# A change to a kernel

A Trainium2 kernel in raw Bass. Each change is traced through the code before it is run; then its result is given, and at the end why.

## The inputs

The reference program's inputs, by name, type and shape:

~~~text
x: float32 [2, 2048, 512]
ctx_1024: float32 [2, 128, 512]
mask_BxS2_ik0: int32 [2, 128]
g_xattn: float32 [1]
g_ffn: float32 [1]
L0_xattn_w_q: float32 [512, 512]
L0_xattn_w_kv: float32 [512, 1024]
L0_xattn_w_proj: float32 [512, 512]
L0_xattn_b_proj: float32 [512]
L0_xattn_g_x: float32 [512]
L0_xattn_b_x: float32 [512]
L0_xattn_g_kv: float32 [512]
L0_xattn_b_kv: float32 [512]
L0_ffn_ln_gamma: float32 [512]
L0_ffn_ln_beta: float32 [512]
L0_ffn_fc1_q: int32 [512, 2048]
L0_ffn_fc1_scales: float32 [4, 2048]
L0_ffn_fc1_bias: float32 [2048]
L0_ffn_fc2_q: int32 [2048, 512]
L0_ffn_fc2_scales: float32 [16, 512]
L0_ffn_fc2_bias: float32 [512]
~~~

## The kernel

This version passes the check below. Parts that the changes do not touch are left out, as marked.

~~~python
from contextlib import ExitStack
import numpy as np
import concourse.bass as bass
from concourse import mybir
F32 = mybir.dt.float32
F32R = mybir.dt.float32r
F16 = mybir.dt.float16
BF16 = mybir.dt.bfloat16
I32 = mybir.dt.int32
ALU = mybir.AluOpType
ACT = mybir.ActivationFunctionType
AX = mybir.AxisListType
P = 128
HEAD = 32
HG = P // HEAD
# ... lines 16 to 18 left out
def after(eng, semaphore, count):
    if not isinstance(count, int) or count > 0:
        eng.wait_ge(semaphore, count)
def build(nc, x, ctx, mask, g_xattn, g_ffn, w_q, w_kv, w_proj, b_proj, g_x, b_x, g_kv, b_kv,
          ln_gamma, ln_beta, fc1_q, fc1_scales, fc1_bias, fc2_q, fc2_scales, fc2_bias, out):
    B, S, D = x.shape
    KEYS = ctx.shape[1]
    F = fc1_q.shape[1]
    KB = D // P
# ... lines 28 to 30 left out
    SCALE = HEAD ** -0.5
# ... lines 32 to 40 left out
    with ExitStack() as whole:
# ... lines 42 to 52 left out
        pool_pause, act_pause = sb("pool_pause", [P, 1], F32), sb("act_pause", [P, 1], F32)
# ... lines 54 to 62 left out
        ones16 = sb("ones16", [P, HEAD], BF16)
        maxima = [sb(f"maxima{n}", [P, TT, HG], F32) for n in range(2)]
        GROUP = 4
        w1_loaded, w2_loaded = ([whole.enter_context(nc.semaphore(f"w{w}_loaded{n}")) for n in range(FB // GROUP)]
                                for w in (1, 2))
        x1_stored = [whole.enter_context(nc.semaphore(f"x1_stored{n}")) for n in range(2)]
# ... lines 69 to 122 left out
        def load_w1(eng, n):
# ... lines 124 to 126 left out
        def load_w2(eng, n):
            blocks = slice(GROUP * n, GROUP * (n + 1))
            eng.dma_start(q2_raw[:, blocks, :], fc2_q.rearrange("(f p) d -> p f d", p=P)[:, blocks, :]).then_inc(w2_loaded[n], 16)
            eng.dma_start(s2_raw[:, blocks, :], fc2_scales[blocks, :].partition_broadcast(P)).then_inc(w2_loaded[n], 16)
        with ExitStack() as attn:
# ... lines 132 to 139 left out
            k_pack = ab("k_pack", [P, HG, KB, B * KEYS], F32R)
# ... lines 141 to 143 left out
def split_product(nc, out, stationary, moving, blocks=None):
    n = len(stationary)
    for k in blocks or range(n):
# ... lines 147 to 151 left out
def attention(nc, env):
    g = env.get
    eps, pause, pool_pause, x1_stored = g("eps"), g("pause"), g("pool_pause"), g("x1_stored")
    (wq_hi, wq_lo, wp_hi, wp_lo, k_hi, k_pack, v_parts, fill_col, ones16, bp_rows, max_row, ident, expo,
     gx_c, bx_c, gkv_c, bkv_c, x_chunks, x_tiles, x1_tiles, ctx, mask, cols, gates, half_gate, b2_rows) = (g(n) for n in (
         "wq_hi", "wq_lo", "wp_hi", "wp_lo", "k_hi", "k_pack", "v_parts", "fill_col", "ones16", "bp_rows",
         "max_row", "ident", "expo", "gx_c", "bx_c", "gkv_c", "bkv_c", "x_chunks", "x_tiles", "x1_tiles", "ctx", "mask",
         "cols", "gates", "half_gate", "b2_rows"))
    B, D, KB, FB, TT, KEYS, NCHUNK, SCALE = (g(n) for n in ("B", "D", "KB", "FB", "TT", "KEYS", "NCHUNK", "SCALE"))
# ... lines 161 to 166 left out
    UNITS = NCHUNK * KB
    PER = 2 * KB
# ... lines 169 to 171 left out
    PACK = 3 * HEAD + 1
    with ExitStack() as scope:
# ... lines 174 to 202 left out
        inv_den, den_t = sb("inv_den", [P, CHUNK], F32), sb("den_t", [P, CHUNK // HEAD, HEAD], F32)
# ... lines 204 to 209 left out
        inv_t = sb("inv_t", [P, CHUNK // HEAD, 1], F32)
# ... lines 211 to 219 left out
        (vec_loaded, ctx_loaded, mask_loaded, gate_loaded, wk_loaded, wv_loaded, wq_loaded, wp_loaded, bias_loaded, ident_ready,
         pool_step, dve_step, vec_t, cols_ready, tanh_ready, ctx_stats, ctx_rstd, ctx_normed, ctx_turned, ctx_t_ready,
         k_done, k_taken, minus_ones, v_done, wq_hi_ready, wq_lo_ready, wp_hi_ready, wp_lo_ready, bias_scaled,
         fill_ready, k_top_ready, k_rest_ready, k_hi_loaded, k_pack_loaded, v_first, v_rest_ready, v_second, v_ready,
         wp_scaled, setup_over) = (sem(n) for n in (
             "vec_loaded", "ctx_loaded", "mask_loaded", "gate_loaded", "wk_loaded", "wv_loaded", "wq_loaded", "wp_loaded",
             "bias_loaded", "ident_ready", "pool_step", "dve_step", "vec_t", "cols_ready", "tanh_ready", "ctx_stats",
             "ctx_rstd", "ctx_normed", "ctx_turned", "ctx_t_ready", "k_done", "k_taken", "minus_ones", "v_done",
             "wq_hi_ready", "wq_lo_ready", "wp_hi_ready", "wp_lo_ready", "bias_scaled", "fill_ready", "k_top_ready",
             "k_rest_ready", "k_hi_loaded", "k_pack_loaded", "v_first", "v_rest_ready", "v_second", "v_ready", "wp_scaled",
             "setup_over"))
# ... lines 231 to 233 left out
        (stats_some, stats_ready, ln_step, rstd_ready, norm_ready, xt_turned, xt_f_ready, xt_hi_ready, xt_lo_ready,
         q_done, q_hi_ready, q_lo_ready, max_done, max_taken, max_turned, max_row_ready, s_done,
         p_f_ready, p_hi_ready, p_lo_dve, p_lo_pool, pv_done, den_turned, den_inv_t, den_inv, o_f_ready, o_hi_ready, o_lo_ready,
         proj_done, x1_ready, res_biased) = (sem(n) for n in (
             "stats_some", "stats_ready", "ln_step", "rstd_ready", "norm_ready", "xt_turned", "xt_f_ready",
             "xt_hi_ready", "xt_lo_ready", "q_done", "q_hi_ready", "q_lo_ready", "max_done",
             "max_taken", "max_turned", "max_row_ready", "s_done", "p_f_ready", "p_hi_ready", "p_lo_dve",
             "p_lo_pool", "pv_done", "den_turned", "den_inv_t", "den_inv", "o_f_ready", "o_hi_ready", "o_lo_ready", "proj_done", "x1_ready",
             "res_biased"))
        def real(i, k, n):
            return not isinstance(i, int) or 0 <= PER * i + k < n
        def before_in_slot(i, k):
            return PER // 2 * i + k // 2
        def head_rows(j):
            return slice(HEAD * j, HEAD * (j + 1))
        def every_step(eng, step, setup):
            for k in range(FIRST, PER):
                if k in setup:
                    setup[k]()
                step(0, k)
            with eng.Fori(1, LOOPS - 1) as i:
                for k in range(PER):
                    step(i, k)
            for k in range(LAST - PER * (LOOPS - 1)):
                step(LOOPS - 1, k)
        def load_vectors(eng, which):
            for n in which:
                v, at = vectors[n], n * KB
                eng.dma_start(vec_rows[at:at + v.shape[0] // P, :], v.rearrange("(n p) -> n p", p=P)).then_inc(vec_loaded, 16)
        def proj_bank(i, k):
            return ps_qm if not real(i, k + KB, UNITS) and k % 2 else ps_xp
        block = scope.enter_context(nc.Block())
        @block.sync
        def _(sp):
            def load_x(i, c):
                if real(i, KB * c, UNITS + KB):
                    n = 2 * i + c
                    source = x_chunks[c % 2, i + c // 2, :, :, :] if real(i, KB * c, UNITS) else x1_chunks[0, 0, :, :, :]
                    if not real(i, KB * c, UNITS):
                        for stored in x1_stored:
                            sp.wait_ge(stored, 16 * TT // 2)
                    sp.lower_val(source.offset * 4)
# ... lines 276 to 284 stand in the diff
                    load_x(i, k // KB + 3)
# ... lines 286 to 303 stand in the diff
                    target = x1_tiles[c % 2, i + c // 2, t, :, :]
                    sp.lower_val(target.offset * 4)
                    after(sp, x1_ready, PER * i + tile + 1)
                    sp.dma_start(target, x1_out[t % 2][:, :]).then_inc(x1_stored[t % 2], 16)
                if real(i, k + 1, UNITS):
                    pack_maxima(i, k + 1)
                if real(i, k + 2, UNITS):
                    pack_queries(i, k + 2)
            def pack_maxima(i, k):
                v = PER * i + k
                sp.lower_val(v + 1)
                after(sp, max_row_ready, v + 1)
                for j in range(HG):
                    sp.dma_start(q_pack[k % 2][3 * HEAD:PACK, j, :].bitcast(F32),
                                 max_row[k % 2][j:j + 1, :].bitcast(F32)).then_inc(max_packed[k % 2], 16)
            def pack_queries(i, k):
                v = PER * i + k
                sp.lower_val(v + 1)
                sp.lower_val(HG * (v - 1))
                after(sp, q_hi_ready, v + 1)
                after(sp, q_lo_ready, v + 1)
                after(sp, s_done, HG * (v - 1))
                for n, part in enumerate((q_hi, q_lo, q_hi)):
                    for j in range(HG):
                        sp.dma_start(q_pack[k % 2][head_rows(n), j, :].bitcast(F32), part[k % 2][head_rows(j), :].bitcast(F32)
                                     ).then_inc(q_packed[k % 2], 16)
            def pack_keys():
                sp.wait_ge(k_top_ready, 1)
                for j in range(HG):
                    at = head_rows(j)
                    sp.dma_start(k_hi[at, :, :, j, :].bitcast(F32), k_top[at, :, :].bitcast(F32).rearrange("p m (b k) -> p m b k", b=B)
                                 ).then_inc(k_hi_loaded, 16)
                    for n in range(2):
                        sp.dma_start(k_pack[head_rows(n), j, :, :].bitcast(F32), k_top[at, :, :].bitcast(F32)
                                     ).then_inc(k_pack_loaded, 16)
                sp.wait_ge(k_rest_ready, 1)
                for j in range(HG):
                    sp.dma_start(k_pack[head_rows(2), j, :, :].bitcast(F32), k_rest[head_rows(j), :, :].bitcast(F32)
# ... lines 342 to 354 left out
            for k in range(FIRST, LAST):
                if k in setup:
                    setup[k]()
                step(0, k)
        @block.tensor
        def _(pe):
            def queries(i, k, blocks):
                v, c, m = PER * i + k, (k // KB) % 2, k % KB
                if 0 in blocks:
# ... lines 364 to 367 left out
                last = split_product(nc, ps_qm[:, :], [(wq_hi[:, n, block], wq_lo[:, n, block]) for n in range(KB)],
                                     [(xt_hi[c][:, n, :], xt_lo[c][:, n, :]) for n in range(KB)], blocks)
                if KB - 1 in blocks:
                    last.then_inc(q_done, 1)
# ... lines 372 to 387 left out
            def scores(i, k, j):
# ... lines 389 to 393 left out
                nc.tensor.matmul(ps_s[j % 2][:, :], k_pack[0:PACK, j, m, b * KEYS:(b + 1) * KEYS], q_pack[k % 2][0:PACK, j, :],
                                 start=True, stop=True).then_inc(s_done, 1)
            def weighted_values(i, k):
                v, b, m = PER * i + k, (k // KB) % 2, k % KB
                after(pe, p_hi_ready, HG * (v + 1))
                after(pe, p_lo_dve, HG // 2 * (v + 1))
                after(pe, p_lo_pool, HG // 2 * (v + 1))
                after(pe, o_f_ready, v)
                terms = [(v_parts[0], p_hi), (v_parts[1], p_hi), (v_parts[2], p_hi), (v_parts[0], p_lo), (v_parts[1], p_lo)]
                for n, (part, probs) in enumerate(terms):
                    for j in range(HG):
                        h = HG * m + j
                        nc.tensor.matmul(ps_o[HEAD * j:HEAD * (j + 1), :], part[:, b, h * HEAD:(h + 1) * HEAD], probs[j][:, :],
                                         start=(n == 0), stop=(n == len(terms) - 1))
                for n, probs in enumerate((p_hi, p_lo)):
                    for j in range(HG):
                        last = nc.tensor.matmul(ps_den[HEAD * j:HEAD * (j + 1), :], ones16[:, :], probs[j][:, :],
# ... lines 411 to 420 left out
            def project(i, k, blocks):
                tile, c, t = PER * i + k, (k // KB) % 2, k % KB
                chunk = 2 * i + k // KB
                after(pe, o_hi_ready, KB * chunk + max(blocks) + 1)
                after(pe, o_lo_ready, KB * chunk + max(blocks) + 1)
                if 0 in blocks:
                    after(pe, x1_ready, tile if real(i, k + KB - 1, UNITS) else tile - 1)
                    turned = tile + 5 + AHEAD + 1
                    after(pe, xt_f_ready, min(turned, UNITS + KB) if isinstance(i, int) else turned)
                tokens = slice(t * P, (t + 1) * P)
                last = split_product(nc, proj_bank(i, k)[:, :], [(o_hi[c][:, n, tokens], o_lo[c][:, n, tokens]) for n in range(KB)],
                                     [(wp_hi[:, n, :], wp_lo[:, n, :]) for n in range(KB)], blocks)
                if KB - 1 in blocks:
                    last.then_inc(proj_done, 1)
            def step(i, k):
# ... lines 436 to 451 left out
                    scores(i, k, 0)
                    scores(i, k, 1)
                if real(i, k - 5, UNITS) and not real(i, k - 5 + KB, UNITS):
                    if k % 2:
                        for blocks in (first, second):
                            project(i, k - 5, blocks)
                            project(i, k - 4, blocks)
                    return
                if real(i, k - 5, UNITS):
                    project(i, k - 5, first)
                if real(i, k, UNITS):
                    scores(i, k, 2)
                if real(i, k - 5, UNITS):
                    project(i, k - 5, second)
                if real(i, k, UNITS):
                    scores(i, k, 3)
            def turn_context():
                pe.wait_ge(ident_ready, 1)
                pe.wait_ge(vec_loaded, 16 * len(vectors))
                nc.tensor.transpose(ps_cols[:, 0:NV], vec_rows[:, :], ident[0:NV, 0:NV]).then_inc(vec_t, 1)
                pe.wait_ge(ctx_normed, 1)
                for k in range(KB):
                    if k >= 2:
                        pe.wait_ge(ctx_t_ready, k - 1)
                    for b in range(B):
                        last = nc.tensor.transpose(ps_ctx[k % 2][:, b * KEYS:(b + 1) * KEYS], ctx_sb[:, b, k * P:(k + 1) * P],
                                                   ident[:, :])
                    last.then_inc(ctx_turned, 1)
                pe.wait_ge(ctx_t_ready, KB)
            def keys(m):
                pe.wait_ge(wk_loaded, 16)
                for k in range(KB):
                    last = nc.tensor.matmul(ps_k[m][:, 0:B * KEYS], wkv[:, k, m * P:(m + 1) * P], ctx_t[:, k, :],
# ... lines 485 to 491 stand in the diff
                pe.wait_ge(wv_loaded, 16)
                pe.wait_ge(cols_ready, 1)
                for b in range(B):
                    if b == 1:
                        pe.wait_ge(k_taken, 3)
                    for k in range(KB):
                        last = nc.tensor.matmul(ps_v[b][:, :], ctx_t[:, k, b * KEYS:(b + 1) * KEYS], wkv[:, k, D:2 * D],
# ... lines 499 to 504 stand in the diff
                pe.wait_ge(minus_ones, 1)
            def first_values():
# ... lines 507 to 513 stand in the diff
        @block.scalar
        def _(act):
            def take_queries(i, k):
                v = PER * i + k
                after(act, q_done, v + 1)
                after(act, q_packed[k % 2], 16 * 3 * HG * before_in_slot(i, k))
                nc.scalar.activation(q_hi[k % 2][:, :], ps_qm[:, :], ACT.Identity, scale=SCALE).then_inc(q_hi_ready, 1)
            def probabilities(i, k, j):
                v, b = PER * i + k, (k // KB) % 2
                if isinstance(i, int) and v == 0 and j == 0:
                    act.wait_ge(fill_ready, 1)
                    act.wait_ge(setup_over, 2)
                after(act, s_done, HG * v + j + 1)
                after(act, p_lo_dve if j < HG // 2 else p_lo_pool, HG // 2 * (v - 1) + j % (HG // 2) + 1)
                nc.scalar.activation(p_f[j][:, :], ps_s[j % 2][:, :], ACT.Exp, bias=fill_col[:, b:b + 1]).then_inc(p_f_ready, 1)
                after(act, pv_done, v)
                nc.scalar.activation(p_hi[j][:, :], ps_s[j % 2][:, :], ACT.Exp, bias=fill_col[:, b:b + 1]).then_inc(p_hi_ready, 1)
            def take_x(i, k):
                job, n = PER * i + k, k % KB
                gain, shift = (gx_c, bx_c) if real(i, k, UNITS) else (lng_c, lnb_c)
                after(act, xt_turned, job + 1)
                after(act, q_done, KB * (2 * i + k // KB - 1))
                nc.scalar.activation(xt_hi[k // KB % 2][:, n, :], ps_xp[:, :], ACT.Identity, bias=shift[:, n:n + 1],
                                     scale=gain[:, n:n + 1]).then_inc(xt_hi_ready, 1)
                after(act, xt_lo_ready, job - 1)
                nc.scalar.activation(xt_f[n % 2][:, :], ps_xp[:, :], ACT.Identity, bias=shift[:, n:n + 1],
                                     scale=gain[:, n:n + 1]).then_inc(xt_f_ready, 1)
            def take_maxima(i, k):
                v = PER * i + k
                after(act, max_turned, v + 1)
                after(act, max_packed[k % 2], 16 * HG * before_in_slot(i, k))
                nc.scalar.copy(max_row[k % 2][:, :], ps_max[1][0:HG, :]).then_inc(max_row_ready, 1)
            def outputs_hi(i, k):
                v, c, m = PER * i + k, (k // KB) % 2, k % KB
# ... lines 548 to 551 left out
            def step(i, k):
# ... lines 553 to 563 left out
                if isinstance(i, int):
                    last_steps(PER * i + k)
            def small_loads():
                load_vectors(act, range(5, len(vectors)))
                act.dma_start(gates[:, 0:1], g("g_xattn").partition_broadcast(P)).then_inc(gate_loaded, 16)
                act.dma_start(gates[:, 1:2], g("g_ffn").partition_broadcast(P)).then_inc(gate_loaded, 16)
                act.dma_start(mask_rows[:, :], mask.rearrange("b k -> (b k)").partition_broadcast(P)).then_inc(mask_loaded, 16)
                for b in range(B):
                    act.dma_start(mask_col[:, b:b + 1], mask[b, :].rearrange("(k a) -> k a", a=1)).then_inc(mask_loaded, 16)
                act.wait_ge(gate_loaded, 32)
                nc.scalar.activation(gates[:, :], gates[:, :], ACT.Tanh).then_inc(tanh_ready, 1)
                act.wait_ge(tanh_ready, 1)
                nc.scalar.mul(half_gate[:, :], gates[:, 1:2], 0.5).then_inc(tanh_ready, 1)
                act.wait_ge(cols_ready, 1)
                for k in range(KB):
                    act.wait_ge(ctx_turned, k + 1)
                    nc.scalar.activation(ctx_t[:, k, :], ps_ctx[k % 2][:, 0:B * KEYS], ACT.Identity,
                                         bias=bkv_c[:, k:k + 1], scale=gkv_c[:, k:k + 1]).then_inc(ctx_t_ready, 1)
            def query_weights():
                act.wait_ge(wq_loaded, 16)
                nc.scalar.copy(wq_hi[:, :, :], wq_raw[:, :, :]).then_inc(wq_hi_ready, 1)
            def projection_weights():
                act.wait_ge(wp_loaded, 16)
                nc.scalar.activation(wp_raw[:, :, :], wp_raw[:, :, :], ACT.Identity, scale=gates[:, 0:1]).then_inc(wp_scaled, 1)
                act.wait_ge(wp_scaled, 1)
                nc.scalar.copy(wp_hi[:, :, :], wp_raw[:, :, :]).then_inc(wp_hi_ready, 1)
                act.wait_ge(bias_loaded, 32)
                nc.scalar.activation(bp_rows[:, :], bp_rows[:, :], ACT.Identity, scale=gates[:, 0:1]).then_inc(bias_scaled, 1)
                nc.scalar.activation(b2_rows[:, :], b2_rows[:, :], ACT.Identity, scale=half_gate[:, :])
            def values_first_part():
                for b in range(B):
                    act.wait_ge(v_done, b + 1)
                    nc.scalar.copy(v_parts[0][:, b, :], ps_v[b][:, :]).then_inc(v_first, 1)
            def values_second_part():
                for b in range(B):
# ... lines 599 to 604 stand in the diff
                                   0: values_second_part})
        @block.vector
        def _(dve):
            def take_max(i, k, tiles):
                v = PER * i + k
                after(dve, max_turned, v - 1)
                for t in tiles:
                    after(dve, max_done, TT * v + t + 1)
                    nc.vector.reduce_max(maxima[k % 2][:, t, :], ps_max[t % 2][:, :].rearrange("p (j n) -> p j n", j=HG),
                                         AX.X).then_inc(max_taken, 1)
            def queries_lo(i, k):
                v = PER * i + k
                after(dve, q_hi_ready, v + 1)
                after(dve, q_packed[k % 2], 16 * 3 * HG * before_in_slot(i, k))
                nc.vector.scalar_tensor_tensor(out=q_lo[k % 2][:, :], in0=ps_qm[:, :], scalar=SCALE,
                                               in1=q_hi[k % 2][:, :].bitcast(F32), op0=ALU.mult, op1=ALU.subtract
                                               ).then_inc(q_lo_ready, 1)
            def invert_sums(i, k):
                v = PER * i + k
                after(dve, pv_done, v + 1)
                nc.vector.transpose(den_t[:, :, :], ps_den[:, :]).then_inc(den_turned, 1)
                after(dve, den_turned, v + 1)
                nc.vector.reciprocal(inv_t[:, :, :], den_t[:, :, 0:1]).then_inc(den_inv_t, 1)
                after(dve, den_inv_t, v + 1)
                after(dve, o_f_ready, v)
                nc.vector.transpose(inv_den[:, :], inv_t[:, :, :].to_broadcast([P, CHUNK // HEAD, HEAD])).then_inc(den_inv, 1)
            def normalise(i, k):
                v = PER * i + k
                after(dve, o_hi_ready, v - 1)
                after(dve, o_lo_ready, v - 1)
                after(dve, den_inv, v + 1)
                nc.vector.tensor_tensor(o_f[k % 2][:, :], ps_o[:, :], inv_den[:, :], ALU.mult).then_inc(o_f_ready, 1)
            def probabilities_lo(i, k, j):
                v = PER * i + k
                if isinstance(i, int) and v == 0 and j == 0:
                    dve.wait_ge(setup_over, 2)
                after(dve, p_f_ready, HG * v + j + 1)
                after(dve, p_hi_ready, HG * v + j + 1)
                nc.vector.tensor_tensor(p_lo[j][:, :], p_f[j][:, :], p_hi[j][:, :], ALU.subtract).then_inc(p_lo_dve, 1)
# ... lines 644 to 646 left out
                after(dve, res_biased, tile + 1)
                if real(i, k - 2, UNITS):
                    after(dve, x1_stored[k % 2], 8 * (tile - k % 2))
                nc.vector.tensor_tensor(x1_out[k % 2][:, :], proj_bank(i, k)[:, :], x_res[k % 2][:, :], ALU.add).then_inc(x1_ready, 1)
            def row_stats(i, c):
                if not real(i, KB * c, UNITS + KB):
                    return
                chunk = 2 * i + c
                after(dve, x_loaded, 16 * (chunk + 1))
                for t in range(TT):
                    nc.vector.bn_stats(stats[:, t, :], x_in[:, t, :]).then_inc(stats_some, 1)
                after(dve, rstd_ready, chunk)
                after(dve, stats_some, TT * (chunk + 1))
                nc.vector.memset(pause[:, :], 0.0)
                for t in range(TT):
                    last = nc.vector.bn_aggr(mean_var[:, t, :], stats[:, t, :])
                last.then_inc(stats_ready, 1)
            def normalise_rows(i, c):
                if not real(i, KB * c, UNITS + KB):
                    return
                chunk = 2 * i + c
                after(dve, rstd_ready, chunk + 1)
                after(dve, stats_ready, chunk + 1)
                after(dve, xt_turned, KB * chunk)
                for t in range(TT):
                    nc.vector.tensor_scalar(x_norm[:, t, :], x_in[:, t, :], mean_var[:, t, 0:1], ln_r[:, t:t + 1],
                                            ALU.subtract, ALU.mult).then_inc(norm_ready, 1)
            def step(i, k):
                if real(i, k + 1, UNITS):
                    take_max(i, k + 1, (0, 1))
                if real(i, k - 6, UNITS):
                    add_residual(i, k - 6)
                if real(i, k + 1, UNITS):
# ... lines 680 to 686 stand in the diff
                if real(i, k - 1, UNITS):
                    invert_sums(i, k - 1)
                if real(i, k, UNITS):
                    probabilities_lo(i, k, 0)
                    probabilities_lo(i, k, 1)
                if real(i, k - 1, UNITS):
                    normalise(i, k - 1)
                if isinstance(i, int):
                    last_steps(PER * i + k)
            done = [0]
            def link(ins):
                done[0] += 1
                ins.then_inc(dve_step, 1)
                dve.wait_ge(dve_step, done[0])
            def context_rows():
                nc.vector.memset(k_hi[:, :, :, :, :].bitcast(F32), 0.0)
                dve.wait_ge(ctx_loaded, 16)
                for b in range(B):
                    last = nc.vector.bn_stats(ctx_bn[:, b, :], ctx_sb[:, b, :])
                link(last)
                for b in range(B):
                    last = nc.vector.bn_aggr(ctx_mv[:, b, :], ctx_bn[:, b, :])
                last.then_inc(ctx_stats, 1)
                dve.wait_ge(ctx_rstd, 1)
                for b in range(B):
                    last = nc.vector.tensor_scalar(ctx_sb[:, b, :], ctx_sb[:, b, :], ctx_mv[:, b, 0:1], ctx_r[:, b:b + 1],
                                                   ALU.subtract, ALU.mult)
                last.then_inc(ctx_normed, 1)
                dve.wait_ge(vec_t, 1)
                nc.vector.tensor_copy(cols[:, :], ps_cols[:, 0:NV]).then_inc(cols_ready, 1)
            def masks():
                dve.wait_ge(mask_loaded, 16 * (1 + B))
                nc.vector.tensor_scalar(masked[:, :], mask_rows[:, :], 0.0, None, ALU.is_equal)
# ... lines 720 to 726 left out
            def key_parts():
                dve.wait_ge(wq_hi_ready, 1)
                half = slice(0, KB // 2)
                nc.vector.tensor_tensor(wq_lo[:, half, :], wq_raw[:, half, :], wq_hi[:, half, :].bitcast(F32),
                                        ALU.subtract).then_inc(wq_lo_ready, 1)
                for m in range(KB):
                    dve.wait_ge(k_done, m + 1)
                    last = nc.vector.tensor_tensor(k_full[:, m, :], ps_k[m][:, 0:B * KEYS], valid[:, :], ALU.mult)
                    last.then_inc(k_taken, 1)
            def key_means():
                dve.wait_ge(k_taken, KB)
                link(nc.vector.reduce_sum(k_sum[:, :, :], k_full[:, :, :].rearrange("p m (b k) -> p m b k", b=B), AX.X))
                for b in range(B):
                    last = nc.vector.tensor_scalar(k_mean[:, :, b], k_sum[:, :, b], inv_divisor[:, b:b + 1], None, ALU.mult)
                link(last)
                for m in range(KB):
                    for b in range(B):
                        keys = slice(b * KEYS, (b + 1) * KEYS)
                        last = nc.vector.scalar_tensor_tensor(
                            out=k_full[:, m, keys], in0=masked[:, keys], scalar=k_mean[:, m, b:b + 1],
                            in1=k_full[:, m, keys], op0=ALU.mult, op1=ALU.add)
                link(last)
                nc.vector.tensor_copy(k_top[:, :, :], k_full[:, :, :]).then_inc(k_top_ready, 1)
                dve.wait_ge(k_top_ready, 1)
                nc.vector.tensor_tensor(k_rest[:, :, :], k_full[:, :, :], k_top[:, :, :].bitcast(F32), ALU.subtract).then_inc(k_rest_ready, 1)
            def value_parts():
                for b in range(B):
                    dve.wait_ge(v_first, b + 1)
                    nc.vector.tensor_tensor(v_rest[:, b, :], ps_v[b][:, :], v_parts[0][:, b, :], ALU.subtract).then_inc(v_rest_ready, 1)
                for b in range(B):
                    dve.wait_ge(v_second, b + 1)
                    last = nc.vector.tensor_tensor(v_parts[2][:, b, :], v_rest[:, b, :], v_parts[1][:, b, :], ALU.subtract)
                last.then_inc(v_ready, 1)
                nc.vector.memset(pause[:, :], 0.0).then_inc(setup_over, 1)
            def last_steps(u):
# ... lines 762 to 768 stand in the diff
                tile = PER * i + k
                after(pool, res_loaded[k % 2], 8 * (tile - k % 2) + 16)
                nc.gpsimd.tensor_tensor(x_res[k % 2][:, :], x_res[k % 2][:, :], bp_rows[:, :], ALU.add).then_inc(res_biased, 1)
            def outputs_lo(i, k):
                v, c, m = PER * i + k, (k // KB) % 2, k % KB
                after(pool, o_hi_ready, v + 1)
                if m == 0:
                    after(pool, proj_done, KB * (2 * i + k // KB - 1))
                nc.gpsimd.tensor_tensor(o_lo[c][:, m, :], o_f[k % 2][:, :], o_hi[c][:, m, :].bitcast(F32),
                                        ALU.subtract).then_inc(o_lo_ready, 1)
            def x_lo(i, k):
                c, n, chunk = k // KB, k % KB, 2 * i + k // KB
                after(pool, xt_f_ready, PER * i + k + 1)
                after(pool, q_done, KB * (chunk - 1))
                nc.gpsimd.tensor_tensor(xt_lo[c % 2][:, n, :], xt_f[n % 2][:, :], xt_hi[c % 2][:, n, :].bitcast(F32),
                                        ALU.subtract).then_inc(xt_lo_ready, 1)
            def probabilities_lo(i, k, j):
                v = PER * i + k
                if isinstance(i, int) and v == 0 and j == 2:
                    pool.wait_ge(setup_over, 2)
                after(pool, p_f_ready, HG * v + j + 1)
                after(pool, p_hi_ready, HG * v + j + 1)
                nc.gpsimd.tensor_tensor(p_lo[j][:, :], p_f[j][:, :], p_hi[j][:, :], ALU.subtract).then_inc(p_lo_pool, 1)
            def row_scales(i, c):
                if not real(i, KB * c, UNITS + KB):
                    return
                chunk = 2 * i + c
                after(pool, stats_ready, chunk + 1)
                after(pool, norm_ready, TT * chunk)
                var = mean_var[:, :, 1]
                nc.gpsimd.tensor_tensor(ln_a[:, :], var, eps[:, :], ALU.add).then_inc(ln_step, 1)
                after(pool, ln_step, 6 * chunk + 1)
                nc.gpsimd.tensor_tensor(ln_r1[:, :], ln_a[:, :], expo[:, 0, :], ALU.pow).then_inc(ln_step, 1)
# ... lines 802 to 804 left out
                nc.gpsimd.tensor_tensor(ln_c[:, :], ln_b[:, :], ln_r1[:, :], ALU.mult).then_inc(ln_step, 1)
                after(pool, ln_step, 6 * chunk + 4)
                nc.gpsimd.tensor_tensor(ln_a[:, :], ln_c[:, :], eps[:, :], ALU.add).then_inc(ln_step, 1)
                after(pool, ln_step, 6 * chunk + 5)
                nc.gpsimd.tensor_tensor(ln_r2[:, :], ln_a[:, :], expo[:, 0, :], ALU.pow).then_inc(ln_step, 1)
                after(pool, ln_step, 6 * chunk + 6)
                nc.gpsimd.tensor_tensor(ln_r[:, :], ln_r1[:, :], ln_r2[:, :], ALU.mult).then_inc(rstd_ready, 1)
                if not real(i, KB * c, UNITS):
                    pool.wait_ge(tanh_ready, 2)
                    nc.gpsimd.tensor_tensor(ln_s2[:, :], ln_a[:, :], expo[:, 1, :], ALU.pow).then_inc(ln_step, 1)
                    after(pool, ln_step, 6 * chunk + 7)
                    nc.gpsimd.tensor_tensor(u_scale[:, :], ln_s2[:, :], gates[:, 1:2].to_broadcast([P, TT]), ALU.mult)
            def step(i, k):
                if real(i, k + AHEAD, UNITS + KB):
                    x_lo(i, k + AHEAD)
                if real(i, k - 5, UNITS):
                    bias_residual(i, k - 5)
                if k % KB == 0 and k != -KB:
                    row_scales(i, k // KB + 2)
                if real(i, k, UNITS):
                    probabilities_lo(i, k, 2)
                    probabilities_lo(i, k, 3)
                if real(i, k - 1, UNITS):
                    outputs_lo(i, k - 1)
            done = [0]
            def link(ins):
                done[0] += 1
                ins.then_inc(pool_step, 1)
                pool.wait_ge(pool_step, done[0])
            def constants():
                link(nc.gpsimd.memset(ident[:, :], 0.0))
                nc.gpsimd.affine_select(out=ident[:, :], in_=ident[:, :], compare_op=ALU.not_equal, fill=1.0, base=0,
                                        pattern=[[-1, P]], channel_multiplier=1).then_inc(ident_ready, 1)
                nc.gpsimd.memset(ones16[:, :], 1.0)
# ... lines 839 to 866 stand in the diff
    (gates, half_gate, expo, b2_rows, ident, lng_c, lnb_c, b1_c, x1_chunks, out_chunks, fc2_q, fc2_scales, s1_raw, q1_raw,
     s2_raw, q2_raw, load_w1, load_w2, w1_loaded, w2_loaded) = (g(n) for n in (
         "gates", "half_gate", "expo", "b2_rows", "ident", "lng_c", "lnb_c", "b1_c", "x1_chunks", "out_chunks",
         "fc2_q", "fc2_scales", "s1_raw", "q1_raw", "s2_raw", "q2_raw", "load_w1", "load_w2", "w1_loaded", "w2_loaded"))
    x1_norm, ht_f, ht_hi, ht_lo = (g(n) for n in ("x_norm", "xt_f", "xt_hi", "xt_lo"))
    (w1_hi, w1_lo, w2_hi, w2_lo, y_f, y_hi, y_lo, w_steps, weights, weights_hi, w1_ready, w2_ready) = (g(n) for n in (
        "w1_hi", "w1_lo", "w2_hi", "w2_lo", "y_f", "y_hi", "y_lo", "w_steps", "weights", "weights_hi", "w1_ready",
        "w2_ready"))
    x1 = [g("x_in"), g("x1_1")]
    stats, mean_var, ln_a, ln_r1, ln_b, ln_c, ln_r2, ln_s2, ln_r, u_scale = (
        g(n) for n in ("stats", "mean_var", "ln_a", "ln_r1", "ln_b", "ln_c", "ln_r2", "ln_s2", "ln_r", "u_scale"))
    D, KB, FB, TT, NCHUNK, GROUP = (g(n) for n in ("D", "KB", "FB", "TT", "NCHUNK", "GROUP"))
    LAG = 2
    PER = 2 * FB
    STEPS = NCHUNK * FB
    LOOPS = STEPS // PER
    with ExitStack() as scope:
        def sem(name):
            return scope.enter_context(nc.semaphore(name))
        def psum(name):
            return scope.enter_context(nc.psum_tensor(name, [P, 512], F32))
        ps_y = [psum("ps_y0"), psum("ps_y1")]
        ps_h = [psum("ps_h0"), psum("ps_h1")]
        ps_z = [psum(f"ps_z{t}") for t in range(TT)]
        x1_loaded = [sem("x1_loaded0"), sem("x1_loaded1")]
        out_stored, last_stored = [sem("out_stored0"), sem("out_stored1")], sem("last_stored")
        (stats_some, stats_ready, ln_step, scales_ready, norm_ready, sum_ready, base_ready, h_turned, h_f_ready,
         h_hi_ready, h_lo_ready, y_done, y_f_ready, y_hi_ready, y_lo_ready, z_done, z_used, out_ready) = (
            sem(n) for n in ("f_stats_some", "f_stats_ready", "f_ln_step", "f_scales_ready", "f_norm_ready",
                             "sum_ready", "base_ready", "h_turned", "h_f_ready", "h_hi_ready", "h_lo_ready", "y_done",
                             "y_f_ready", "y_hi_ready", "y_lo_ready", "z_done", "z_used", "out_ready"))
        def every_step(eng, step):
            for k in range(-2, PER):
                step(0, k)
            with eng.Fori(1, LOOPS - 1) as i:
                for k in range(PER):
                    step(i, k)
            for k in range(PER + LAG + 1):
                step(LOOPS - 1, k)
        def real(i, k):
            return not isinstance(i, int) or 0 <= PER * i + k < STEPS
# ... lines 908 to 911 left out
        def _(sp):
            def step(i, k):
                c, f = k // FB, k % FB
                if isinstance(i, int) and i == 0 and k in (-2, LOAD + 1):
                    half = FB // GROUP // 2
                    for n in range(half) if k == -2 else range(half, 2 * half):
                        if n > 0:
                            load_w1(sp, n)
                            load_w2(sp, n)
                if f == LOAD and real(i, FB * (c + 1)):
                    chunk = 2 * i + c + 1
                    if isinstance(i, int) and i == 0 and c == 0:
# ... lines 924 to 942 left out
            every_step(sp, step)
# ... lines 944 to 947 left out
        def _(pe):
            def hidden(i, k):
                s, c, f = PER * i + k, (k // FB) % 2, k % FB
                if isinstance(i, int) and i == 0 and k < FB:
# ... lines 952 to 959 left out
            def sums(i, k):
                s, f = PER * i + k, k % FB
                if isinstance(i, int) and i == 0 and k < FB:
# ... lines 963 to 985 left out
            def step(i, k):
# ... lines 987 to 992 left out
            every_step(pe, step)
        @block.scalar
        def _(act):
            def step(i, k):
# ... lines 997 to 1002 left out
                if isinstance(i, int) and i == 0 and k in w_steps and k >= 0:
# ... lines 1004 to 1013 left out
            every_step(act, step)
        @block.vector
        def _(dve):
            def split_hidden(i, k):
                s, f = PER * i + k, k % FB
                if isinstance(i, int) and s == 0:
# ... lines 1020 to 1045 left out
            def step(i, k):
# ... lines 1047 to 1051 left out
                if isinstance(i, int) and i == 0 and k in w_steps and k >= 0:
# ... lines 1053 to 1081 left out
            every_step(dve, step)
        @block.gpsimd
        def _(pool):
            def step(i, k):
# ... lines 1086 to 1114 left out
            every_step(pool, step)
# ... lines 1116 to 1132 left out
~~~

## The check

Each version is built for the chip and then run in the instruction-level simulator with its race detector on. The run must end, and the outputs must be finite and agree with the reference within bounds. A version can fail by a data race, a semaphore race, a deadlock, NaN or inf, wrong values, a read of memory that it has not written, or a refusal by the build. The simulator fills memory that was never written with NaN and refuses most reads of bytes that still belong to an earlier tile.

## Change 1, to the kernel above

~~~diff
--- before.py
+++ after.py
@@ -276,9 +276,6 @@
                     after(sp, norm_ready, TT * n)
                     sp.dma_start(x_in[:, :, :], source).then_inc(x_loaded, 16)
             def step(i, k):
-                if isinstance(i, int) and PER * i + k == UNITS - 2:
-                    sp.wait_ge(q_done, UNITS)
-                    g("load_w1")(sp, 0)
                 if k == FIRST:
                     load_x(i, 0)
                 if k % KB == 2:
@@ -286,18 +283,13 @@
                 tile = k - 4
                 if isinstance(i, int) and PER * i + tile == 0:
                     sp.wait_ge(wq_lo_ready, 2)
-                    sp.wait_ge(wp_lo_ready, 1)
+                    sp.wait_ge(wp_lo_ready, 2)
                 if real(i, tile, UNITS):
                     c, t = tile // KB, tile % KB
                     source = x_tiles[c % 2, i + c // 2, t, :, :]
                     sp.lower_val(source.offset * 4)
                     after(sp, x1_ready, PER * i + tile - 1)
                     sp.dma_start(x_res[t % 2][:, :], source).then_inc(res_loaded[t % 2], 16)
-                if isinstance(i, int) and PER * i + k == UNITS:
-                    sp.wait_ge(s_done, HG * UNITS)
-                    sp.wait_ge(p_lo_dve, HG // 2 * UNITS)
-                    sp.wait_ge(p_lo_pool, HG // 2 * UNITS)
-                    g("load_w2")(sp, 0)
                 tile = k - 6
                 if real(i, tile, UNITS):
                     c, t = tile // KB, tile % KB
@@ -485,7 +477,6 @@
                                             start=(k == 0), stop=(k == KB - 1))
                 last.then_inc(k_done, 1)
             def first_queries():
-                values()
                 pe.wait_ge(wq_hi_ready, 1)
                 pe.wait_ge(wq_lo_ready, 2)
             def values():
@@ -499,6 +490,7 @@
                                                 start=(k == 0), stop=(k == KB - 1))
                     last.then_inc(v_done, 1)
             def first_maxima():
+                values()
                 pe.wait_ge(k_hi_loaded, 16 * HG)
             def first_scores():
                 pe.wait_ge(k_pack_loaded, 16 * 3 * HG)
@@ -507,7 +499,7 @@
                 pe.wait_ge(v_ready, 1)
             def first_projection():
                 pe.wait_ge(wp_hi_ready, 1)
-                pe.wait_ge(wp_lo_ready, 1)
+                pe.wait_ge(wp_lo_ready, 2)
             every_step(pe, step, {-8: turn_context, -6: lambda: [keys(m) for m in (0, 1)], -5: lambda: keys(2),
                                   -4: lambda: keys(3), -2: first_queries, -1: first_maxima, 0: first_scores, 1: first_values,
                                   5: first_projection})
@@ -599,6 +591,14 @@
                     act.wait_ge(v_rest_ready, b + 1)
                     nc.scalar.copy(v_parts[1][:, b, :], v_rest[:, b, :]).then_inc(v_second, 1)
             def last_steps(u):
+                if u == UNITS - 2:
+                    act.wait_ge(q_done, UNITS)
+                    g("load_w1")(act, 0)
+                if u == UNITS:
+                    act.wait_ge(s_done, HG * UNITS)
+                    act.wait_ge(p_lo_dve, HG // 2 * UNITS)
+                    act.wait_ge(p_lo_pool, HG // 2 * UNITS)
+                    g("load_w2")(act, 0)
                 if u in (UNITS + 1, UNITS + 3):
                     g("weights_hi")(act, 0, (u - UNITS) // 2)
             every_step(act, step, {-8: small_loads, -5: query_weights, -2: projection_weights, -1: values_first_part,
@@ -680,7 +680,7 @@
                     take_max(i, k + 1, (2, 3))
                 if real(i, k + 2, UNITS):
                     queries_lo(i, k + 2)
-                if k % KB == 0:
+                if k % KB == 0 and k != -KB:
                     row_stats(i, k // KB + 2)
                 if k % KB == 1:
                     normalise_rows(i, k // KB + 2)
@@ -762,7 +762,7 @@
                 if u in (UNITS + 1, UNITS + 3):
                     dve.wait_ge(proj_done, UNITS - KB)
                     g("weights")(dve, 0, (u - UNITS) // 2)
-            every_step(dve, step, {-8: context_rows, -7: masks, -4: lambda: [key_parts(), key_means()], 0: value_parts})
+            every_step(dve, step, {-8: context_rows, -7: masks, -4: lambda: [key_parts(), row_stats(0, 1), key_means()], 0: value_parts})
         @block.gpsimd
         def _(pool):
             def bias_residual(i, k):
@@ -839,28 +839,30 @@
                 nc.gpsimd.memset(expo[:, 1, :], 0.5)
                 nc.gpsimd.memset(eps[:, :], EPS)
                 link(nc.gpsimd.memset(expo[:, 0, :], -0.5))
+                nc.gpsimd.memset(k_pack[3 * HEAD:PACK, :, :, :].bitcast(F32), -1.0).then_inc(minus_ones, 1)
+                pool.wait_ge(minus_ones, 1)
                 pool.wait_ge(ctx_stats, 1)
                 link(nc.gpsimd.tensor_scalar(var_eps[:, :], ctx_mv[:, :, 1], EPS, None, ALU.add))
                 nc.gpsimd.tensor_tensor(ctx_r[:, :], var_eps[:, :], expo[:, 0, 0:B], ALU.pow).then_inc(ctx_rstd, 1)
-                pool.wait_ge(ctx_rstd, 1)
-                nc.gpsimd.memset(k_pack[3 * HEAD:PACK, :, :, :].bitcast(F32), -1.0).then_inc(minus_ones, 1)
-                pool.wait_ge(minus_ones, 1)
             def query_weights_lo():
                 pool.wait_ge(wq_hi_ready, 1)
                 for k in range(KB // 2, KB):
                     last = nc.gpsimd.tensor_tensor(wq_lo[:, k, :], wq_raw[:, k, :], wq_hi[:, k, :].bitcast(F32), ALU.subtract)
                 last.then_inc(wq_lo_ready, 1)
-            def projection_weights_lo():
+            def second_scales():
                 row_scales(0, 1)
+            def projection_weights_lo(blocks):
                 pool.wait_ge(wp_hi_ready, 1)
-                for k in range(KB):
+                for k in blocks:
                     last = nc.gpsimd.tensor_tensor(wp_lo[:, k, :], wp_raw[:, k, :], wp_hi[:, k, :].bitcast(F32), ALU.subtract)
                 last.then_inc(wp_lo_ready, 1)
-                nc.gpsimd.memset(pool_pause[:, :], 0.0).then_inc(setup_over, 1)
+                if KB - 1 in blocks:
+                    nc.gpsimd.memset(pool_pause[:, :], 0.0).then_inc(setup_over, 1)
             def first_outputs():
                 pool.wait_ge(bias_scaled, 1)
-            every_step(pool, step, {-8: constants, -4: query_weights_lo, -2: projection_weights_lo,
-                              4: first_outputs})
+            every_step(pool, step, {-8: constants, -4: query_weights_lo, -2: second_scales,
+                              -1: lambda: projection_weights_lo(range(KB // 2)),
+                              0: lambda: projection_weights_lo(range(KB // 2, KB)), 4: first_outputs})
 def feed_forward(nc, env):
     g = env.get
     eps, pause, act_pause = g("eps"), g("pause"), g("act_pause")
~~~

### Trace

1. The hunks, in order.
- sync `step`: the `load_w1(sp, 0)` block at `UNITS - 2` (wait on `q_done`) and the `load_w2(sp, 0)` block at `UNITS` (waits on `s_done`, `p_lo_dve`, `p_lo_pool`) go. The `wp_lo_ready` wait before the first `x_res` load becomes 2.
- tensor: `values()` moves from `first_queries` (-2) to `first_maxima` (-1). It touches `ctx_t`, `wkv`, `ps_v`, `v_done`. `first_projection` waits for `wp_lo_ready` 2.
- scalar `last_steps`: gains both weight loads with the same waits.
- vector `step`: `row_stats` is skipped at k = -4. The -4 setup becomes `key_parts`, `row_stats(0, 1)`, `key_means`.
- gpsimd `constants`: the -1.0 memset of `k_pack` row 96 goes before the `ctx_stats` wait, and the `ctx_rstd` wait goes.
- gpsimd: `row_scales(0, 1)` becomes the -2 setup. `projection_weights_lo` is split over -1 and 0, with `setup_over` in the second half.

2. Constants. The head and tile counts suggest KB = 4, PER = 8, TT = 4, HG = 4, and the setup keys begin at -8. FIRST and AHEAD are in omitted lines.

3. Is any wait on `wp_lo_ready` left with the old count? Each call ends in one `last.then_inc(wp_lo_ready, 1)`, so `range(0, 2)` gives 1 and `range(2, 4)` gives 2. Sync waits for 2 at k = 4 and PE waits for 2 at setup 5. Pool supplies both by its setup 0, after `wp_hi_ready` from the scalar setup -2. Pool's own steps -1 and 0 need nothing from projection. Both printed consumers are right.

4. Does `setup_over` still reach 2, and only after the whole split? `if KB - 1 in blocks` is false for `range(2)` and true for `range(2, 4)`, so Pool contributes one and `value_parts` contributes one. Scalar waits at v = 0 and so does Pool at j = 2 inside its step 0, which follows Pool's setup 0. Vector waits in step 0, after its own setup 0. Pool setup 0 waits for nothing that scalar step 0 produces. No cycle.

5. Do the chunk-1 statistics run exactly once? Old: vector step -4 called `row_stats(0, 2 - 1)`. New: the setup calls `row_stats(0, 1)` and the step guard skips k = -4. In the Fori, k is 0 to 7, so k = 0 and 4 still give chunks 2i + 2 and 2i + 3. At k = -8 chunk 0 runs. Semaphore totals are unchanged.

6. Can the earlier `row_stats(0, 1)` stall `key_means`? It waits for `x_loaded` 32. Sync issues chunk 1 at k = -6, since -6 % 4 = 2 and -6 // 4 + 3 = 1, after `norm_ready` 4. Vector supplies that in step -7 by `normalise_rows(0, 0)`. It also waits for `rstd_ready` 1, from Pool's `row_scales(0, 0)` in step -8. `pack_keys` on sync needs `k_top_ready`, now behind this wait; a cycle would need `pack_keys` ahead of the sync step -6. Its position is in omitted lines, though its first consumer is PE at -1. Nothing printed closes a cycle.

7. Are `stats` and `mean_var` safe there? The `bn_aggr` calls follow `after(dve, stats_some, 8)`, so all eight `bn_stats` have finished. The overwrite of `mean_var` follows `rstd_ready` 1, Pool's last product from chunk 0; Vector's own chunk-0 reads precede `norm_ready`, which gates the x reload whose completion is awaited. `key_means` begins by waiting `k_taken` KB, and `link` counts only its own instructions. These accesses are ordered.

8. Does `normalise_rows(0, 1)` at vector step -3 get its scale? It waits for `rstd_ready` 2, from Pool setup -2. That is the same Pool position as before, because the old setup began with `row_scales(0, 1)`. Pool steps -4 and -3 come first in both versions. The `ln_step` order is unchanged.

9. Pool constants. Does the earlier memset race? PE reads row 96 only after `minus_ones`, and the key DMAs fill rows 0 to 95. After the memset, `link` on `var_eps` precedes the pow that makes `ctx_r`. The removed `ctx_rstd` wait had no reader of `ctx_r` on Pool; Vector keeps `dve.wait_ge(ctx_rstd, 1)`. `expo[:, 0, :]` is waited by its `link`. The Trainium skill's GPSIMD reference warns that consecutive Pool instructions are no barrier between cores; the remaining producers and readers here carry waits. Whether older bytes lie under `k_pack` cannot be seen.

10. Moving `values()`: can it deadlock? PE step -2 issues the first queries, needing `wq_hi_ready` and `wq_lo_ready` 2. Scalar takes them in its step -2, then setup -1 waits for `v_done` 1 and 2. PE setup -1 calls `values()` before waiting for `k_hi_loaded`. Its waits are `wv_loaded`, `cols_ready` and `k_taken` 3, the last from vector setup -4. Vector setup 0 then waits on `v_first`. PE setup 1 waits `v_ready`. The chain runs forward.

11. Does the PSUM of `values()` collide with live work? In the passing order, `ps_v` stays live through PE steps -2 and -1, since Vector reads it at setup 0. So it cannot share banks with `ps_qm` or `ps_max`, which those steps write. `first_values` waits for `v_ready` before `weighted_values`, which fits use of `ps_o` and `ps_den`. The old liveness therefore covers the new, shorter one.

12. The reverse matter: `values()` also carried `k_taken` 3 ahead of the first write of `ps_qm`. If `ps_qm` shared a bank with `ps_k[0]` to `ps_k[2]`, queries(0) could now overwrite keys before Vector takes them, since `wq_lo_ready` fires before the `k_taken` increments. The printed waits alone do not exclude that. The bank table is in omitted lines, and seven banks besides `ps_xp` leave room for four key outputs without `ps_qm`. The same holds for `q_hi` against `wkv` memory. This stays open but nothing printed supports a fault.

13. Maxima and scores: are key banks released? `k_hi_loaded` follows `k_top_ready`, which follows `k_taken` 4. Both uses are behind it at -1, whatever the bank table.

14. Weight loads on scalar. `last_steps` runs for int i with u = PER*i + k, reaching UNITS - 2 and UNITS in the tail. Is `q_done` UNITS reachable? Queries for v = UNITS - 1 belong to k = UNITS - 3, judging by the `k + 2` lead of `queries_lo`, so it is earlier. At u = UNITS, the last `s_done` and both last `p_lo` increments come from work of step UNITS - 1. Neither Vector nor Pool needs scalar's later steps for them.

15. Do the moved waits protect the same bytes? All four waits moved with the DMAs. `scores` follows the packed queries and maxima, so `s_done` 4*UNITS covers the packing DMAs' reads too; the two `p_lo` counts cover `p_f` readers. `q_done` covers the last reads of the query weights. `weights_hi(act, 0, 0)` follows at UNITS + 1, after the issue at UNITS; Vector's `weights` at UNITS + 1 can wait for `w1_loaded[0]`. The feed-forward sync step still skips n = 0, so there is one load each. The DMA reference allows plain DMAs from ACT as from SP, and completion still rests on the same semaphore with both increments.

16. Weighing. Counts, chunk order and engine legality all close. The riskiest new access is PE's `ps_qm` write in step -2 without the earlier `k_taken` 3; its safety rests on an unseen bank table, with a PSUM race as the alternative. The moved `ps_v` writes close on `k_taken` 3 and on liveness. The forecast is a pass, with that reservation.

Verdict before the run: it passes the check (chance of passing: 77 in 100).

### Result

The version passed the check. It also gave the right result on a Trainium2 chip.

## Why change 1 passed

A near version failed with a data race:

~~~text
RaceCondition: Serialization hazard (Pool instruction with Q7 core 6 writing SBUF partitions 96-111 then Pool instruction with Q7 core 0 writing SBUF partitions 96-111): the earlier instruction is Pool instruction #21 and engine Pool is only synchronized with Pool instructions through #20 when the current instruction issues; two Q7 cores both reading, or both writing, the same 16 SBUF partitions at the same time can corrupt data and hang the Pool engine (seen on trn2 hardware). Make the Pool engine wait for the earlier instruction's completion before it issues the current one.
Earlier instruction:
[cut]
~~~

From that version to this one:

~~~diff
--- before.py
+++ after.py
@@ -840,12 +840,9 @@
                 nc.gpsimd.memset(eps[:, :], EPS)
                 link(nc.gpsimd.memset(expo[:, 0, :], -0.5))
+                nc.gpsimd.memset(k_pack[3 * HEAD:PACK, :, :, :].bitcast(F32), -1.0).then_inc(minus_ones, 1)
+                pool.wait_ge(minus_ones, 1)
                 pool.wait_ge(ctx_stats, 1)
                 link(nc.gpsimd.tensor_scalar(var_eps[:, :], ctx_mv[:, :, 1], EPS, None, ALU.add))
                 nc.gpsimd.tensor_tensor(ctx_r[:, :], var_eps[:, :], expo[:, 0, 0:B], ALU.pow).then_inc(ctx_rstd, 1)
-            def minus_row():
-                pool.wait_ge(ctx_rstd, 1)
-                pool.wait_ge(ctx_normed, 1)
-                nc.gpsimd.memset(k_pack[3 * HEAD:PACK, :, :, :].bitcast(F32), -1.0).then_inc(minus_ones, 1)
-                pool.wait_ge(minus_ones, 1)
             def query_weights_lo():
                 pool.wait_ge(wq_hi_ready, 1)
@@ -864,5 +861,5 @@
             def first_outputs():
                 pool.wait_ge(bias_scaled, 1)
-            every_step(pool, step, {-8: constants, -5: minus_row, -4: query_weights_lo, -2: second_scales,
+            every_step(pool, step, {-8: constants, -4: query_weights_lo, -2: second_scales,
                               -1: lambda: projection_weights_lo(range(KB // 2)),
                               0: lambda: projection_weights_lo(range(KB // 2, KB)), 4: first_outputs})
~~~

The most fragile spot is the Pool memset of `k_pack[3 * HEAD:PACK, ...]`. It starts at partition 96, so its core 0 works on partitions 96-111; a full-height Pool instruction serves those with core 6. The message gives the rule: two Q7 cores must not both write the same 16 partitions at once, so Pool must wait for the earlier instruction's completion.

Here the memset directly follows `link(nc.gpsimd.memset(expo[:, 0, :], -0.5))`, whose `pool.wait_ge(pool_step, done[0])` holds it back. `pool.wait_ge(minus_ones, 1)` protects the other side, before the next full-height Pool instruction, the `tensor_scalar` into `var_eps`.

The near version put it in `minus_row` at -5. Its `ctx_rstd` wait covers only work up to the pow. Pool steps before -5 had since issued start-0 work, such as `row_scales(0, 0)`, whose final multiply increments `rstd_ready`. `ctx_normed` does not cover that either. The message says the earlier instruction is #21 and Pool is synchronized through #20. The later instruction, with core 0 on partitions 96-111, is this memset, the only printed Pool instruction that starts at 96. The earlier is likely the last multiply of `row_scales` or an `x_lo` subtract; its name is cut. In the kernel before the change, `pool.wait_ge(ctx_rstd, 1)` stood directly between the pow and the memset. Moving the memset up made that wait unnecessary.

The trace in hindsight. The forecast was right. Step 9 came nearest but closed the memset only for data: "The removed `ctx_rstd` wait had no reader of `ctx_r` on Pool" is true, yet that wait also separated cores 6 and 0 on partitions 96-111. Neither the start-96 core map nor `link` as the guard was named. Steps 2, 6, 9, 11 and 12 rest partly on left-out lines; step 12's "leave room for four key outputs" is a guess. The pass settles the simulator side of the `ps_qm` and `k_pack` memory doubts; the chip run gave the right result.

To carry over. When a Pool instruction whose operand starts at a partition other than 0 is moved, check that Pool waits for completion of the preceding Pool instruction on those partitions and again before the next one, even where no data is shared.
